# A change to a kernel

A Trainium2 kernel in raw Bass. Each change is traced through the code before it is run; then its result is given, and at the end why.

## The inputs

From the reference program:

~~~python
kernel_name = 'mk_dlrm_tower_d1_rec_r8_4579c4'
~~~

The reference program's inputs, by name, type and shape:

~~~text
dense_ctx: float32 [512, 16]
ids: int32 [512, 32]
tbl_0: float32 [12500, 256]
tbl_1: float32 [1250, 256]
tbl_2: float32 [1000, 256]
tbl_3: float32 [12500, 256]
tbl_4: float32 [1250, 256]
tbl_5: float32 [1000, 256]
tbl_6: float32 [12500, 256]
tbl_7: float32 [1250, 256]
tbl_8: float32 [1250, 256]
tbl_9: float32 [1000, 256]
tbl_10: float32 [1250, 256]
tbl_11: float32 [1250, 256]
tbl_12: float32 [1250, 256]
tbl_13: float32 [1000, 256]
tbl_14: float32 [1000, 256]
tbl_15: float32 [1250, 256]
tbl_16: float32 [1250, 256]
tbl_17: float32 [12500, 256]
tbl_18: float32 [12500, 256]
tbl_19: float32 [12500, 256]
tbl_20: float32 [1000, 256]
tbl_21: float32 [1000, 256]
tbl_22: float32 [1000, 256]
tbl_23: float32 [1250, 256]
tbl_24: float32 [1000, 256]
tbl_25: float32 [1250, 256]
tbl_26: float32 [1000, 256]
tbl_27: float32 [1250, 256]
tbl_28: float32 [1250, 256]
tbl_29: float32 [1000, 256]
tbl_30: float32 [1250, 256]
tbl_31: float32 [1000, 256]
W_top1: float32 [512, 512]
b_top1: float32 [512]
W_top2: float32 [512, 256]
b_top2: float32 [256]
W_top3: float32 [256, 1]
~~~

## The kernel

This version passes the check below. Lines that stand in the diff are not repeated here, as marked.

~~~python
import concourse.bass as bass
from concourse import mybir
from contextlib import ExitStack
FIELDS = 32
DIM = 256
BATCH = 512
CONTEXT = 16
HIDDEN1 = 512
HIDDEN2 = 256
P = 128
LANES = P // FIELDS
HALVES = DIM // P
BLOCK = P
GROUPS = BLOCK // LANES
BLOCKS = BATCH // BLOCK
PAIR = 2
PAIRS = GROUPS // PAIR
QUAD = 4
QUADS = GROUPS // QUAD
PER_QUAD = QUAD // PAIR
OCTET = 8
OCTETS = GROUPS // OCTET
PER_OCTET = OCTET // PAIR
COLS = FIELDS // (P // FIELDS)
# ... lines 25 to 35 stand in the diff
    int32 = mybir.dt.int32
    ALU = mybir.AluOpType
    ACT = mybir.ActivationFunctionType
    ctx = ExitStack()
    with ctx:
        def sb(name, shape, dt=fp32):
            return ctx.enter_context(nc.sbuf_tensor(name, shape, dt))
        def ps(name, shape):
            return ctx.enter_context(nc.psum_tensor(name, shape, fp32))
        def sem(name):
            return ctx.enter_context(nc.semaphore(name))
        ids_sb = sb("ids_sb", [P, 1 + BLOCKS * GROUPS], int32)
        rows_now = [sb(f"rows_now{half}", [P, REFILL], int32) for half in range(2)]
# ... lines 49 to 57 stand in the diff
        w3_sb = sb("w3_sb", [P, N2])
# ... lines 59 to 64 stand in the diff
        h2 = sb("h2", [P, N2, BLOCK])
        y = sb("y", [1, BATCH])
# ... lines 67 to 78 stand in the diff
        ident_set = sem("ident_set")
        gathered = [sem(f"gathered{s}") for s in range(GROUPS)]
        w1_in = sem("w1_in")
        w1c_in = sem("w1c_in")
        w2_in = sem("w2_in")
        w3_in = sem("w3_in")
# ... lines 85 to 100 stand in the diff
        y_done = sem("y_done")
# ... lines 102 to 108 stand in the diff
        stored = sem("stored")
        block = ctx.enter_context(nc.Block())
        @block.sync
        def _(sp):
            sp.dma_start(ids_sb[:, :], ids).then_inc(ids_in, 16)
            sp.dma_start(b1_sb[:, :], b1).then_inc(b1_in, 16)
            sp.dma_start(b2_sb[:, :], b2).then_inc(b2_in, 16)
            sp.dma_start(w3_sb[:, :], w3).then_inc(w3_in, 16)
            sp.dma_start(context_sb[:, :], context_t).then_inc(context_in, 16)
            sp.dma_start(w1c_sb[:, :], w1c).then_inc(w1c_in, 16)
            for i in range(W1_LOADS):
                sp.wait_ge(gathered[PAIR * (i + 1)], 16)
                planes = slice(i * COLS // W1_LOADS, (i + 1) * COLS // W1_LOADS)
                sp.dma_start(w1_sb[:, planes, :], w1[:, planes, :]).then_inc(w1_in, 16)
            sp.wait_ge(gathered[PAIR * (W1_LOADS + 1)], 16)
            sp.dma_start(w2_sb[:, :, :], w2.rearrange("(k p) m -> p k m", p=P)).then_inc(w2_in, 16)
            sp.wait_ge(y_copied, BLOCKS)
            sp.dma_start(out, y[:, :]).then_inc(stored, 16)
            sp.wait_ge(stored, 16)
        @block.gpsimd
        def _(pool):
            def gather(s):
                pool.indirect_dma_start(
                    emb[:, s, :], None, tables,
                    bass.IndirectOffsetOnAxis(ap=rows_now[s // REFILL][:, s % REFILL:s % REFILL + 1], axis=0),
                ).then_inc(gathered[s], 16)
            pool.memset(ident[:, :], 0.0).then_inc(ident_zero, 1)
            pool.wait_ge(ident_zero, 1)
            pool.affine_select(out=ident[:, :], in_=ident[:, :], compare_op=ALU.not_equal, fill=1.0,
                               base=0, pattern=[[-1, P]], channel_multiplier=1).then_inc(ident_set, 1)
            for s in range(GROUPS):
                if s % REFILL == 0:
                    pool.wait_ge(refilled[s // REFILL], 1)
                gather(s)
            with pool.Fori(1, BLOCKS) as t:
                for s in range(GROUPS):
                    if s % REFILL == 0:
                        pool.wait_ge(refilled[s // REFILL], t + 1)
                    if s % PAIR == 0:
                        pool.wait_ge(transposed, PAIRS * t + (s // PAIR + 1 - PAIRS))
# ... lines 149 to 167 stand in the diff
                for g in range(PAIR):
                    pe.wait_ge(gathered[PAIR * k + g], 16 * t + 16)
                    if g == 0 and not (first and k < 2):
                        pe.wait_ge(rest_set, PAIRS * t + (k - 1))
                    for h in range(HALVES):
                        done = nc.tensor.transpose(turned_ps[k % 2][:, g, h, :],
                                                   emb[:, PAIR * k + g, h * P:(h + 1) * P], ident[:, :])
                done.then_inc(transposed, 1)
            def dots(k, t, first_block=False):
                q, first = divmod(PAIR * k, QUAD)
                pe.wait_ge(rest_set, PAIRS * t + (k + 1))
                if first == 0 and not (first_block and q < 2):
                    pe.wait_ge(z_set, QUADS * t + (q - 1))
                for g in range(PAIR):
                    for h in range(HALVES):
                        parts_of_x = split[:, k % SPLIT_BUFS, g, h, :, :]
# ... lines 184 to 235 stand in the diff
                        done = nc.tensor.matmul(parts_ps[i][c * PART:(c + 1) * PART, :],
                                                z[:, j, q * PART:(q + 1) * PART],
                                                w1_sb[:, j, i * NARROW:(i + 1) * NARROW],
                                                start=(jj == 0), stop=(jj == COLS // PARTS - 1))
# ... lines 240 to 316 stand in the diff
            def columns(at):
                return slice(at, at + REFILL) if isinstance(at, int) else bass.ds(at, REFILL)
# ... lines 319 to 346 stand in the diff
                relu(h2[:, 0, :], h2_ps[0], b2_sb[:, 0:1]).then_inc(h2_dve, 1)
# ... lines 348 to 384 stand in the diff
            dve.wait_ge(ident_set, 1)
            nc.vector.tensor_reduce(fold[:, :], ident[:, :].rearrange("p (c s) -> p s c", c=PARTS),
                                    mybir.AxisListType.X, ALU.add).then_inc(fold_set, 1)
            dve.wait_ge(b1_in, 16)
            dve.wait_ge(b2_in, 16)
# ... lines 390 to 423 stand in the diff
                if not (first and q < 2):
                    act.wait_ge(z_set, QUADS * t + (q - 1))
                for lane in range(LANES):
                    of_lane = slice(lane * FIELDS, (lane + 1) * FIELDS)
# ... lines 428 to 465 stand in the diff
    i, j = np.triu_indices(FIELDS, k=1)
    at[(j // COLS) * FIELDS + i, j % COLS] = np.arange(len(i))
    at[(i // COLS) * FIELDS + j, i % COLS] = np.arange(len(i))
    return at
def kernel(**inputs):
    import numpy as np
    import concourse.bacc as bacc
    from concourse.bass_utils import run_bass_kernel_spmd
    tables = [np.asarray(inputs[f"tbl_{f}"]) for f in range(FIELDS)]
    first_row = np.concatenate([[0], np.cumsum([t.shape[0] for t in tables])[:-1]]).astype(np.int32)
    ids = np.asarray(inputs["ids"]).reshape(BLOCKS, OCTETS, LANES, OCTET, FIELDS)
    w1 = np.asarray(inputs["W_top1"])
    at = _pair_rows()
    w1_planes = np.zeros((P, COLS, HIDDEN1), w1.dtype)
    w1_planes[at >= 0] = w1[at[at >= 0]]
    arrays = {
        "ids": np.concatenate([np.tile(first_row, LANES).reshape(P, 1),
                               ids.transpose(2, 4, 0, 1, 3).reshape(P, BLOCKS * GROUPS)], axis=1),
        "tables": np.concatenate(tables, axis=0),
        "context_t": np.ascontiguousarray(np.asarray(inputs["dense_ctx"]).T),
        "w1": w1_planes,
        "w1c": np.ascontiguousarray(w1[-CONTEXT:]),
        "b1": np.ascontiguousarray(np.asarray(inputs["b_top1"]).reshape(N1, P).T),
        "w2": np.asarray(inputs["W_top2"]),
        "b2": np.ascontiguousarray(np.asarray(inputs["b_top2"]).reshape(N2, P).T),
        "w3": np.ascontiguousarray(np.asarray(inputs["W_top3"]).reshape(N2, P).T),
    }
    nc = bacc.Bacc("TRN2", target_bir_lowering=False, num_devices=1)
    args = [nc.dram_tensor(name, a.shape, mybir.dt.from_np(a.dtype), kind="ExternalInput").ap()
            for name, a in arrays.items()]
    out = nc.dram_tensor("y_out", (1, BATCH), mybir.dt.float32, kind="ExternalOutput").ap()
    dlrm_tower(nc, *args, out)
    r = run_bass_kernel_spmd(nc, [arrays], core_ids=[0])
    return r.results[0]["y_out"].reshape(BATCH, 1)
~~~

## The check

Each version is built for the chip and then run in the instruction-level simulator with its race detector on. The run must end, and the outputs must be finite and agree with the reference within bounds. A version can fail by a data race, a semaphore race, a deadlock, NaN or inf, wrong values, a read of memory that it has not written, or a refusal by the build. The simulator fills memory that was never written with NaN and refuses most reads of bytes that still belong to an earlier tile. The race detector takes semaphore waits and drains, with what follows from them, as order. Queue order serves between TensorE's matmuls and transposes, except in the row-tile case below; on another engine it does not order a compute instruction's write after an earlier compute instruction's read, whatever the distance. It also counts as data races, when nothing orders them, two engines on one PSUM bank and 32-partition quadrant, reads included; two matmuls from different row tiles of one tiling mode into one bank and quadrant; and two Pool instructions in which different Q7 cores both read or both write the same 16 partitions, the cores being counted from each operand's start partition. A wait on an engine's compute instruction covers its earlier compute instructions. Most reads of SBUF or PSUM bytes last written under another tensor's name are refused, padding included.

## Change 1, to the kernel above

~~~diff
--- before.py
+++ after.py
@@ -25,11 +25,11 @@
 N1 = HIDDEN1 // P
 N2 = HIDDEN2 // P
 SPLIT_BUFS = 4
-LAG = 2
 REFILL = GROUPS // 2
 PART = LANES * OCTET
 PARTS = P // PART
 NARROW = HIDDEN1 // 2
+FIRST_PARTS = PER_OCTET + 2
 W1_LOADS = 4
 def dlrm_tower(nc, ids, tables, context_t, w1, w1c, b1, w2, b2, w3, out):
     fp32 = mybir.dt.float32
@@ -49,9 +49,9 @@
         ident = sb("ident", [P, P])
         emb = sb("emb", [P, GROUPS, DIM])
         split = sb("split", [P, SPLIT_BUFS, PAIR, HALVES, 2, P], mybir.dt.float32r)
+        whole = sb("whole", [P, QUAD, HALVES, P])
         halved = sb("halved", [P, 2, QUAD, FIELDS])
         z = sb("z", [P, COLS, BLOCK])
-        z_before = sb("z_before", [P, COLS, BLOCK])
         w1_sb = sb("w1_sb", [P, COLS, HIDDEN1])
         w1c_sb = sb("w1c_sb", [CONTEXT, HIDDEN1])
         w2_sb = sb("w2_sb", [P, N1, HIDDEN2])
@@ -59,6 +59,7 @@
         b1_sb = sb("b1_sb", [P, N1])
         b2_sb = sb("b2_sb", [P, N2])
         context_sb = sb("context_sb", [CONTEXT, BATCH])
+        context_now = sb("context_now", [CONTEXT, BLOCK])
         fold = sb("fold", [P, PART])
         parts = [sb(f"parts{i}", [P, 2, NARROW]) for i in range(2)]
         h1 = sb("h1", [P, N1, BLOCK])
@@ -67,12 +68,11 @@
         turned_ps = [ps("turned_ps0", [P, PAIR, HALVES, P]), ps("turned_ps1", [P, PAIR, HALVES, P])]
         dots_ps = [ps(f"dots_ps{i}", [P, QUAD, 2, P]) for i in range(2)]
         tail_ps = [ps(f"tail_ps{i}", [P, 512]) for i in range(2)]
-        h1_ps = [tail_ps[n % 2][:, 0:BLOCK] for n in range(N1)]
+        parts_ps = [tail_ps[i][:, 0:NARROW] for i in range(2)]
+        folded_ps = [tail_ps[n // 2][:, NARROW + (n % 2) * PART:NARROW + (n % 2 + 1) * PART] for n in range(N1)]
+        late_folded_ps = [dots_ps[0][:, n, 0, 0:PART] for n in range(N1)]
         h2_ps = [tail_ps[m][:, 0:BLOCK] for m in range(N2)]
-        y_ps = tail_ps[0][0:1, BLOCK:2 * BLOCK]
-        parts_ps = [tail_ps[i][:, 0:NARROW] for i in range(2)]
-        folded_ps = [[dots_ps[q % 2][:, (n // 2) * (QUAD // 2) + n % 2, 0, 0:PART] for n in range(N1)]
-                     for q in range(OCTETS)]
+        y_ps = tail_ps[1][0:1, BLOCK:2 * BLOCK]
         ids_in = sem("ids_in")
         refilled = [sem("refilled0"), sem("refilled1")]
         ident_zero = sem("ident_zero")
@@ -85,16 +85,15 @@
         b1_in = sem("b1_in")
         b2_in = sem("b2_in")
         context_in = sem("context_in")
+        context_set = sem("context_set")
         transposed = sem("transposed")
         rounded = sem("rounded")
         rest_set = sem("rest_set")
         dotted = sem("dotted")
         halved_set = sem("halved_set")
         z_set = sem("z_set")
-        z_moved = sem("z_moved")
-        h1_done = sem("h1_done")
-        h1_dve = sem("h1_dve")
-        h1_act = sem("h1_act")
+        z_act = sem("z_act")
+        whole_set = sem("whole_set")
         h2_done = sem("h2_done")
         h2_dve = sem("h2_dve")
         h2_act = sem("h2_act")
@@ -102,7 +101,7 @@
         fold_set = sem("fold_set")
         parts_done = sem("parts_done")
         parts_set = [sem(f"parts_set{i}") for i in range(2)]
-        folded = sem("folded")
+        folded = [sem(f"folded{i}") for i in range(2)]
         folded_dve = sem("folded_dve")
         folded_act = sem("folded_act")
         y_copied = sem("y_copied")
@@ -149,19 +148,28 @@
                     if s % PAIR == 0:
                         pool.nop(nofuse=True)
                     gather(s)
-        def relu_step(k, last):
-            n, rest = (k - 4, 0) if last else divmod(k - 6, 2)
-            return n if 0 <= n < N1 and rest == 0 else None
-        def quad_step(k):
-            q, rest = divmod(k - LAG + 1, PER_QUAD)
-            return q - 1 if rest == 0 and q >= 1 else None
+        LAYER2 = FIRST_PARTS - 1
+        OUTPUT = LAYER2 + PER_OCTET
+        def octet_due(k, offset):
+            q, rest = divmod(k - FIRST_PARTS - offset, PER_OCTET)
+            return (None, None) if rest else (q % OCTETS, 1 if q < 0 else 0)
+        def due(k, offset, first, last):
+            q, back = octet_due(k, offset)
+            if q is None or k == PAIRS or (first and back) or (last and not back and q >= 2):
+                return []
+            return [(q, back)]
         def samples(t):
             return slice(t * BLOCK, (t + 1) * BLOCK) if isinstance(t, int) else bass.ds(t * BLOCK, BLOCK)
-        def octet_step(k, copy_parts, relu_folded):
-            if k in (12, 14):
-                copy_parts((k - 12) // 2)
-            if k in (13, 15):
-                relu_folded((k - 13) // 2)
+        def spread_whole(halve, lanes):
+            octet, place = divmod((QUADS - 1) * QUAD, OCTET)
+            for lane in lanes:
+                at_z = octet * PART + lane * OCTET + place
+                for c in range(P // FIELDS):
+                    at = lane * FIELDS + c * COLS
+                    dst = z[c * FIELDS:(c + 1) * FIELDS, :, at_z:at_z + QUAD]
+                    done = halve(dst.rearrange("p j g -> p g j"),
+                                 dots_ps[(QUADS - 1) % 2][lane * FIELDS:(lane + 1) * FIELDS, :, 0, at:at + COLS])
+            return done
         @block.tensor
         def _(pe):
             def transposes(k, t, first=False):
@@ -184,52 +192,26 @@
                         done = nc.tensor.matmul(dots_ps[q % 2][:, first + g, :, :], parts_of_x[:, 0, :],
                                                 parts_of_x, start=(h == 0), stop=(h == HALVES - 1))
                 done.then_inc(dotted, 1)
-            def first_layer(n, terms, before):
-                if n == 0 and 0 in terms:
-                    pe.wait_ge(z_moved, before + 1)
-                    pe.wait_ge(w1c_in, 16)
-                    pe.wait_ge(w1_in, 16 * W1_LOADS)
-                    pe.wait_ge(context_in, 16)
-                if n >= 2 and 0 in terms:
-                    pe.wait_ge((h1_dve, h1_act)[n % 2], N1 // 2 * before + n // 2)
-                for term in terms:
-                    if term < COLS:
-                        nc.tensor.matmul(h1_ps[n], w1_sb[:, term, n * P:(n + 1) * P], z_before[:, term, :],
-                                         start=(term == 0), stop=False)
-                    else:
-                        nc.tensor.matmul(h1_ps[n], w1c_sb[:, n * P:(n + 1) * P], context_sb[:, samples(before)],
-                                         start=False, stop=True).then_inc(h1_done, 1)
-            def second_layer(m):
-                pe.wait_ge(w2_in, 16)
-                for n in range(N1):
-                    done = nc.tensor.matmul(h2_ps[m], w2_sb[:, n, m * P:(m + 1) * P], h1[:, n, :],
-                                            start=(n == 0), stop=(n == N1 - 1))
-                done.then_inc(h2_done, 1)
-            def output(of):
-                pe.wait_ge(w3_in, 16)
-                for m in range(N2):
-                    pe.wait_ge((h2_dve, h2_act)[m], of + 1)
-                    done = nc.tensor.matmul(y_ps, w3_sb[:, m:m + 1], h2[:, m, :],
-                                            start=(m == 0), stop=(m == N2 - 1))
-                done.then_inc(y_done, 1)
-            def layers_step(k, t):
-                if 4 <= k < 4 + 2 * N1:
-                    n, half = divmod(k - 4, 2)
-                    first_layer(n, range(half * COLS // 2, COLS // 2 + half * (COLS // 2 + 1)), t - 1)
-                if k == 13:
-                    pe.wait_ge(h1_dve, N1 // 2 * t)
-                    pe.wait_ge(h1_act, N1 // 2 * t)
-                if k in (13, 14):
-                    second_layer(k - 13)
-                if k == 15:
-                    output(t - 1)
-            def octet_parts(q, i, t):
-                pe.wait_ge(z_set, QUADS * t + (QUADS // OCTETS) * (q + 1))
-                if q:
-                    pe.wait_ge(parts_set[i], q)
-                elif i == 0:
+            def whole_dots(groups):
+                for g in groups:
+                    for h in range(HALVES):
+                        x = whole[:, g, h, :]
+                        done = nc.tensor.matmul(dots_ps[(QUADS - 1) % 2][:, g, 0, :], x, x,
+                                                start=(h == 0), stop=(h == HALVES - 1))
+                return done
+            def octet_parts(q, i, t, first=False, elsewhere=False):
+                if i == 0:
+                    pe.wait_ge(z_set, QUADS * t + (QUADS // OCTETS) * (q + 1))
+                if q == 0 and i == 0:
+                    pe.wait_ge(context_set, t + 1)
+                if not (first and q == 0):
+                    pe.wait_ge(parts_set[i], OCTETS * t + q)
+                    if not elsewhere:
+                        pe.wait_ge((folded_dve, folded_act)[i], OCTETS * t + q)
+                if q == 0 and not first:
+                    pe.wait_ge((h2_dve, h2_act)[i], t)
+                if q == 1 and i == 1 and not first:
                     pe.wait_ge(y_copied, t)
-                at = t * BLOCK + q * PART
                 for jj in range(COLS // PARTS):
                     for c in range(PARTS):
                         j = c * (COLS // PARTS) + jj
@@ -240,77 +222,95 @@
                     for c in range(PARTS if jj == 0 else 0):
                         units = NARROW // PARTS
                         nc.tensor.matmul(parts_ps[i][c * PART:(c + 1) * PART, c * units:(c + 1) * units],
-                                         context_sb[:, at:at + PART],
+                                         context_now[:, q * PART:(q + 1) * PART],
                                          w1c_sb[:, i * NARROW + c * units:i * NARROW + (c + 1) * units],
                                          start=False, stop=False, skip_group_check=True)
                 done.then_inc(parts_done, 1)
-            def octet_fold(q, t):
-                pe.wait_ge(fold_set, 1)
-                pe.wait_ge(z_set, QUADS * t + (q + 5))
-                if q >= 2:
-                    pe.wait_ge(folded_dve, q - 1)
-                    pe.wait_ge(folded_act, q - 1)
-                for n in range(N1):
-                    i, first = divmod(n * P, NARROW)
-                    if first == 0:
-                        pe.wait_ge(parts_set[i], q + 1)
-                    done = nc.tensor.matmul(folded_ps[q][n], parts[i][:, q % 2, first:first + P], fold[:, :],
+            def octet_fold(q, i, t, to=folded_ps):
+                pe.wait_ge(parts_set[i], OCTETS * t + (q + 1))
+                for n in range(i * N1 // 2, (i + 1) * N1 // 2):
+                    done = nc.tensor.matmul(to[n], parts[i][:, q % 2, n % 2 * P:(n % 2 + 1) * P], fold[:, :],
                                             start=True, stop=True)
-                    if first + P == NARROW:
-                        done.then_inc(folded, 1)
-            def last_step(k, t):
-                if 3 <= k < 3 + N1:
-                    first_layer(k - 3, range(COLS + 1), t - 1)
-                if k == 8:
-                    pe.wait_ge(h1_dve, N1 // 2 * t)
-                    pe.wait_ge(h1_act, N1 // 2 * t)
-                if k in (8, 9):
-                    second_layer(k - 8)
-                if k == 10:
-                    output(t - 1)
-                if k in (11, 13):
-                    octet_parts((k - 11) // 2, 0, t)
-                    octet_parts((k - 11) // 2, 1, t)
-                if k in (12, 14):
-                    octet_fold((k - 12) // 2, t)
-            def last_dots(k, t):
-                if k in (12, 14):
-                    pe.wait_ge(folded_dve, (k - 10) // 2)
-                    pe.wait_ge(folded_act, (k - 10) // 2)
-                dots(k, t)
+                done.then_inc(folded[i], 1)
+            def second_layer(of):
+                pe.wait_ge(folded_dve, OCTETS * of + OCTETS)
+                for m in range(N2):
+                    for n in range(N1):
+                        if m == 0 and n == N1 // 2:
+                            pe.wait_ge(folded_act, OCTETS * of + OCTETS)
+                        done = nc.tensor.matmul(h2_ps[m], w2_sb[:, n, m * P:(m + 1) * P], h1[:, n, :],
+                                                start=(n == 0), stop=(n == N1 - 1))
+                    done.then_inc(h2_done, 1)
+            def output(of):
+                pe.wait_ge(h2_dve, of + 1)
+                pe.wait_ge(h2_act, of + 1)
+                for m in range(N2):
+                    done = nc.tensor.matmul(y_ps, w3_sb[:, m:m + 1], h2[:, m, :],
+                                            start=(m == 0), stop=(m == N2 - 1))
+                done.then_inc(y_done, 1)
+            def block_of(t, steps=PAIRS, first=False, last=False):
+                for k in range(steps):
+                    transposes(k, t, first)
+                    if k:
+                        dots(k - 1, t, first)
+                    elif not first:
+                        dots(PAIRS - 1, t - 1)
+                    if first and k == FIRST_PARTS:
+                        pe.wait_ge(fold_set, 1)
+                        pe.wait_ge(w1_in, 16 * W1_LOADS)
+                        pe.wait_ge(w1c_in, 16)
+                    for q, back in due(k, 0, first, last):
+                        octet_parts(q, 0, t - back, first)
+                    for q, back in due(k, 1, first, last):
+                        octet_parts(q, 1, t - back, first)
+                        octet_fold(q, 0, t - back)
+                    for q, back in due(k, 2, first, last):
+                        octet_fold(q, 1, t - back)
+                    if k == LAYER2 and not first:
+                        second_layer(t - 1)
+                    if k == OUTPUT and not first:
+                        pe.wait_ge(folded_act, OCTETS * t + 1)
+                        output(t - 1)
+            def whole_transposes(g, bank):
+                for h in range(HALVES):
+                    done = nc.tensor.transpose(turned_ps[bank][:, g % PAIR, h, :],
+                                               emb[:, GROUPS - QUAD + g, h * P:(h + 1) * P], ident[:, :])
+                done.then_inc(transposed, 1)
             pe.wait_ge(ident_set, 1)
-            for k in range(PAIRS):
-                transposes(k, 0, first=True)
-                if k >= LAG:
-                    dots(k - LAG, 0, first_block=True)
+            block_of(0, first=True)
+            pe.wait_ge(w2_in, 16)
+            pe.wait_ge(w3_in, 16)
             with pe.Fori(1, BLOCKS - 1) as t:
-                for k in range(PAIRS):
-                    transposes(k, t)
-                    if k < LAG:
-                        dots(k - LAG + PAIRS, t - 1)
-                    else:
-                        dots(k - LAG, t)
-                    layers_step(k, t)
+                block_of(t)
             t = BLOCKS - 1
-            for k in range(PAIRS):
-                transposes(k, t)
-                if k < LAG:
-                    dots(k - LAG + PAIRS, t - 1)
-                else:
-                    last_dots(k - LAG, t)
-                last_step(k, t)
-            last_dots(PAIRS - 2, t)
+            block_of(t, PAIRS - 3, last=True)
+            transposes(PAIRS - 3, t)
+            dots(PAIRS - 4, t)
             octet_parts(2, 0, t)
-            last_dots(PAIRS - 1, t)
+            transposes(PAIRS - 2, t)
+            dots(PAIRS - 3, t)
+            pe.wait_ge(gathered[GROUPS - 2], 16 * BLOCKS)
+            pe.wait_ge(rest_set, PAIRS * t + (PAIRS - 2))
+            whole_transposes(2, 1)
+            pe.wait_ge(whole_set, 1)
+            pe.wait_ge(z_set, QUADS * BLOCKS - 2)
+            whole_dots((0, 1)).then_inc(dotted, 1)
+            pe.wait_ge(gathered[GROUPS - 1], 16 * BLOCKS)
+            whole_transposes(3, 0)
+            pe.wait_ge(whole_set, 2)
+            whole_dots((2,))
+            pe.wait_ge(whole_set, 3)
+            whole_dots((3,)).then_inc(dotted, 1)
             octet_parts(2, 1, t)
-            octet_parts(3, 0, t)
-            octet_parts(3, 1, t)
-            octet_fold(2, t)
-            octet_fold(3, t)
-            pe.wait_ge(folded_dve, OCTETS)
-            pe.wait_ge(folded_act, OCTETS)
-            for m in range(N2):
-                second_layer(m)
+            pe.wait_ge(z_set, QUADS * BLOCKS - 1)
+            octet_fold(2, 0, t, late_folded_ps)
+            pe.wait_ge(z_act, 1)
+            octet_parts(3, 0, t, elsewhere=True)
+            octet_parts(3, 1, t, elsewhere=True)
+            octet_fold(2, 1, t, late_folded_ps)
+            octet_fold(3, 0, t)
+            octet_fold(3, 1, t)
+            second_layer(t)
             output(t)
         @block.vector
         def _(dve):
@@ -319,28 +319,34 @@
             def refill(half, at):
                 nc.vector.tensor_scalar(rows_now[half][:, :], ids_sb[:, at], ids_sb[:, 0:1], None,
                                         ALU.add).then_inc(refilled[half], 1)
-            def spread(q, t):
-                dve.wait_ge(halved_set, QUADS * t + (q + 1))
+            def spread(q, t, lanes, first=False):
                 octet, place = divmod(q * QUAD, OCTET)
-                for lane in range(LANES):
-                    first = octet * PART + lane * OCTET + place
+                if 0 in lanes:
+                    dve.wait_ge(halved_set, QUADS * t + (q + 1))
+                    if place == 0 and not first:
+                        dve.wait_ge(parts_done, 2 * OCTETS * t + (2 * (octet + 1) - 2 * OCTETS))
+                for lane in lanes:
+                    at_z = octet * PART + lane * OCTET + place
                     for c in range(P // FIELDS):
                         at = lane * FIELDS + c * COLS
                         of_lane = slice(lane * FIELDS, (lane + 1) * FIELDS)
-                        dst = z[c * FIELDS:(c + 1) * FIELDS, :, first:first + QUAD]
+                        dst = z[c * FIELDS:(c + 1) * FIELDS, :, at_z:at_z + QUAD]
                         done = nc.vector.tensor_tensor(dst.rearrange("p j g -> p g j"),
                                                        dots_ps[q % 2][of_lane, :, 1, at:at + COLS],
                                                        halved[of_lane, q % 2, :, c * COLS:(c + 1) * COLS], ALU.add)
-                done.then_inc(z_set, 1)
+                if LANES - 1 in lanes:
+                    done.then_inc(z_set, 1)
             def relu(dst, src, bias):
                 return nc.vector.tensor_scalar(dst, src, bias, 0.0, ALU.add, ALU.max)
-            def copy_parts(q):
-                dve.wait_ge(parts_done, 2 * q + 1)
+            def copy_parts(q, t):
+                dve.wait_ge(parts_done, 2 * OCTETS * t + (2 * q + 1))
                 nc.vector.tensor_copy(parts[0][:, q % 2, :], parts_ps[0]).then_inc(parts_set[0], 1)
-            def relu_folded(q):
-                dve.wait_ge(folded, 2 * q + 1)
+            def relu_folded(q, t, first=False, src=folded_ps):
+                dve.wait_ge(folded[0], OCTETS * t + (q + 1))
+                if q == 0 and not first:
+                    dve.wait_ge(h2_done, N2 * t)
                 for n in range(N1 // 2):
-                    done = relu(h1[:, n, q * PART:(q + 1) * PART], folded_ps[q][n], b1_sb[:, n:n + 1])
+                    done = relu(h1[:, n, q * PART:(q + 1) * PART], src[n], b1_sb[:, n:n + 1])
                 done.then_inc(folded_dve, 1)
             def relu_second(t):
                 dve.wait_ge(h2_done, N2 * t + 1)
@@ -348,37 +354,44 @@
             def copy_y(t):
                 dve.wait_ge(y_done, t + 1)
                 nc.vector.tensor_copy(y[:, samples(t)], y_ps).then_inc(y_copied, 1)
-            def layers_step(k, t, last):
-                n = relu_step(k, last)
-                if n is not None and n % 2 == 0:
-                    dve.wait_ge(h1_done, N1 * (t - 1) + (n + 1))
-                    relu(h1[:, n, :], h1_ps[n], b1_sb[:, n:n + 1]).then_inc(h1_dve, 1)
-                if k == (9 if last else 14):
+            def set_context(t, first):
+                if first:
+                    dve.wait_ge(context_in, 16)
+                else:
+                    dve.wait_ge(parts_done, 2 * OCTETS * t)
+                nc.vector.tensor_copy(context_now[:, :], context_sb[:, samples(t)]).then_inc(context_set, 1)
+            def layers_step(k, t, first, last):
+                for q, back in due(k, 1, first, last):
+                    copy_parts(q, t - back)
+                for q, back in due(k, 2, first, last):
+                    relu_folded(q, t - back, first)
+                if k == LAYER2 + 1 and not first:
                     relu_second(t - 1)
-                if k == (11 if last else PAIRS):
+                if k == OUTPUT + 1 and not first:
                     copy_y(t - 1)
-            def block_of(t, first=False, last=False):
-                for k in range(PAIRS + 1):
+            def block_of(t, steps=PAIRS, first=False, last=False):
+                for k in range(steps):
                     if k == PAIRS // 2 + 1 and not last:
                         refill(0, columns(t * GROUPS + (1 + GROUPS)))
-                    if k == PAIRS and not last:
+                    layers_step(k, t, first, last)
+                    if k == LAYER2:
+                        set_context(t, first)
+                    dve.wait_ge(rounded, PAIRS * t + (k + 1))
+                    parts_of_x = split[:, k % SPLIT_BUFS, :, :, :, :]
+                    nc.vector.tensor_tensor(parts_of_x[:, :, :, 1, :], turned_ps[k % 2][:, :, :, :],
+                                            parts_of_x[:, :, :, 0, :].bitcast(fp32),
+                                            ALU.subtract).then_inc(rest_set, 1)
+                    if k == PAIRS - 1 and not last:
                         refill(1, columns(t * GROUPS + (1 + GROUPS + REFILL)))
-                    if not first:
-                        layers_step(k, t, last)
-                    if last:
-                        octet_step(k, copy_parts, relu_folded)
-                    if k < PAIRS:
-                        dve.wait_ge(rounded, PAIRS * t + (k + 1))
-                        parts_of_x = split[:, k % SPLIT_BUFS, :, :, :, :]
-                        nc.vector.tensor_tensor(parts_of_x[:, :, :, 1, :], turned_ps[k % 2][:, :, :, :],
-                                                parts_of_x[:, :, :, 0, :].bitcast(fp32),
-                                                ALU.subtract).then_inc(rest_set, 1)
-                    if k == LAG - 1 and not first:
-                        spread(QUADS - 1, t - 1)
-                    if quad_step(k) == 0 and not first:
-                        dve.wait_ge(z_moved, t)
-                    if quad_step(k) is not None:
-                        spread(quad_step(k), t)
+                    q, second = divmod(k - PER_QUAD, PER_QUAD)
+                    lanes = range(second * LANES // 2, (second + 1) * LANES // 2)
+                    if last and k == steps - 2:
+                        lanes = range(LANES)
+                    if q >= 0:
+                        if not (last and k == steps - 1):
+                            spread(q, t, lanes, first)
+                    elif not first:
+                        spread(QUADS - 1, t - 1, lanes, first)
             dve.wait_ge(ids_in, 16)
             refill(0, columns(1))
             refill(1, columns(1 + REFILL))
@@ -390,34 +403,41 @@
             block_of(0, first=True)
             with dve.Fori(1, BLOCKS - 1) as t:
                 block_of(t)
-            block_of(BLOCKS - 1, last=True)
-            spread(QUADS - 1, BLOCKS - 1)
-            copy_parts(3)
-            relu_folded(2)
-            relu_folded(3)
-            relu_second(BLOCKS - 1)
-            copy_y(BLOCKS - 1)
+            t = BLOCKS - 1
+            block_of(t, PAIRS - 2, last=True)
+            copy_parts(2, t)
+            spread(QUADS - 2, t, range(LANES))
+            dve.wait_ge(dotted, PAIRS * BLOCKS)
+            spread_whole(lambda dst, src: nc.vector.tensor_scalar(dst, src, 0.5, None, ALU.mult),
+                         range(LANES // 2)).then_inc(z_set, 1)
+            relu_folded(2, t, src=late_folded_ps)
+            copy_parts(3, t)
+            relu_folded(3, t)
+            relu_second(t)
+            copy_y(t)
         @block.scalar
         def _(act):
             def relu(dst, src, bias):
                 return nc.scalar.activation(dst, src, ACT.Relu, bias=bias)
-            def copy_parts(q, i=1):
-                act.wait_ge(parts_done, 2 * q + i + 1)
-                nc.scalar.copy(parts[i][:, q % 2, :], parts_ps[i]).then_inc(parts_set[i], 1)
-            def relu_folded(q):
-                act.wait_ge(folded, 2 * q + 2)
+            def copy_parts(q, t):
+                act.wait_ge(parts_done, 2 * OCTETS * t + (2 * q + 2))
+                nc.scalar.copy(parts[1][:, q % 2, :], parts_ps[1]).then_inc(parts_set[1], 1)
+            def relu_folded(q, t, first=False, src=folded_ps):
+                act.wait_ge(folded[1], OCTETS * t + (q + 1))
+                if q == 0 and not first:
+                    act.wait_ge(h2_done, N2 * t)
                 for n in range(N1 // 2, N1):
-                    done = relu(h1[:, n, q * PART:(q + 1) * PART], folded_ps[q][n], b1_sb[:, n:n + 1])
+                    done = relu(h1[:, n, q * PART:(q + 1) * PART], src[n], b1_sb[:, n:n + 1])
                 done.then_inc(folded_act, 1)
             def relu_second(t):
                 act.wait_ge(h2_done, N2 * t + 2)
                 relu(h2[:, 1, :], h2_ps[1], b2_sb[:, 1:2]).then_inc(h2_act, 1)
-            def layers_step(k, t, last):
-                n = relu_step(k, last)
-                if n is not None and n % 2 == 1:
-                    act.wait_ge(h1_done, N1 * (t - 1) + (n + 1))
-                    relu(h1[:, n, :], h1_ps[n], b1_sb[:, n:n + 1]).then_inc(h1_act, 1)
-                if k == (10 if last else 15):
+            def layers_step(k, t, first, last):
+                for q, back in due(k, 2, first, last):
+                    copy_parts(q, t - back)
+                for q, back in due(k, 3, first, last):
+                    relu_folded(q, t - back, first)
+                if k == LAYER2 + 1 and not first:
                     relu_second(t - 1)
             def halve(q, t, first=False):
                 act.wait_ge(dotted, PAIRS * t + PER_QUAD * (q + 1))
@@ -428,38 +448,43 @@
                     done = nc.scalar.activation(halved[of_lane, q % 2, :, :], dots_ps[q % 2][of_lane, :, 0, of_lane],
                                                 ACT.Copy, scale=0.5)
                 done.then_inc(halved_set, 1)
-            def block_of(t, first=False, last=False):
-                for k in range(PAIRS + 1):
-                    if not first:
-                        layers_step(k, t, last)
-                    if last:
-                        octet_step(k, copy_parts, relu_folded)
-                    if k < PAIRS:
-                        act.wait_ge(transposed, PAIRS * t + (k + 1))
-                        if k >= SPLIT_BUFS:
-                            act.wait_ge(dotted, PAIRS * t + (k - SPLIT_BUFS + 1))
-                        nc.scalar.copy(split[:, k % SPLIT_BUFS, :, :, 0, :], turned_ps[k % 2][:, :, :, :])\
-                            .then_inc(rounded, 1)
-                    if k == LAG - 1 and not first:
-                        halve(QUADS - 1, t - 1)
-                    if k == LAG and not first:
-                        act.wait_ge(z_set, QUADS * t)
-                        nc.scalar.copy(z_before[:, :, :], z[:, :, :]).then_inc(z_moved, 1)
-                    if quad_step(k) is not None:
-                        halve(quad_step(k), t, first)
+            def block_of(t, steps=PAIRS, first=False, last=False):
+                for k in range(steps):
+                    layers_step(k, t, first, last)
+                    act.wait_ge(transposed, PAIRS * t + (k + 1))
+                    if not (first and k < SPLIT_BUFS):
+                        act.wait_ge(dotted, PAIRS * t + (k - SPLIT_BUFS + 1))
+                    nc.scalar.copy(split[:, k % SPLIT_BUFS, :, :, 0, :], turned_ps[k % 2][:, :, :, :])\
+                        .then_inc(rounded, 1)
+                    if k % PER_QUAD == 0:
+                        if k:
+                            halve(k // PER_QUAD - 1, t, first)
+                        elif not first:
+                            halve(QUADS - 1, t - 1)
+            def copy_whole(groups, bank, count):
+                act.wait_ge(transposed, count)
+                at = groups[0] % PAIR
+                nc.scalar.copy(whole[:, groups[0]:groups[0] + len(groups), :, :],
+                               turned_ps[bank][:, at:at + len(groups), :, :]).then_inc(whole_set, 1)
             act.wait_ge(b1_in, 16)
             act.wait_ge(b2_in, 16)
             block_of(0, first=True)
             with act.Fori(1, BLOCKS - 1) as t:
                 block_of(t)
-            block_of(BLOCKS - 1, last=True)
-            copy_parts(2, 0)
-            halve(QUADS - 1, BLOCKS - 1)
-            copy_parts(2, 1)
-            copy_parts(3, 1)
-            relu_folded(2)
-            relu_folded(3)
-            relu_second(BLOCKS - 1)
+            t = BLOCKS - 1
+            block_of(t, PAIRS - 2, last=True)
+            copy_whole((0, 1), 0, PAIRS * BLOCKS - 1)
+            halve(QUADS - 2, t)
+            copy_whole((2,), 1, PAIRS * BLOCKS)
+            copy_whole((3,), 0, PAIRS * BLOCKS + 1)
+            act.wait_ge(dotted, PAIRS * BLOCKS)
+            spread_whole(lambda dst, src: nc.scalar.activation(dst, src, ACT.Copy, scale=0.5),
+                         range(LANES // 2, LANES)).then_inc(z_act, 1)
+            copy_parts(2, t)
+            copy_parts(3, t)
+            relu_folded(2, t, src=late_folded_ps)
+            relu_folded(3, t)
+            relu_second(t)
 def _pair_rows():
     import numpy as np
     at = -np.ones((P, COLS), np.int64)
~~~

### Trace

1. The hunks in order.
   - Constants: LAG goes and FIRST_PARTS = 6 arrives.
   - SBUF: `whole` (4 KiB a partition) and `context_now` (0.5 KiB) arrive, `z_before` (4 KiB) goes.
   - PSUM views: parts, folded, h2 and y now share `tail_ps`; `late_folded_ps` lies in `dots_ps[0]`.
   - Semaphores: `context_set`, `z_act`, `whole_set` are new, `folded` becomes a pair, `z_moved` and `h1_*` go.
   - Helpers: `due`, `spread_whole`.
   - Tensor: every block uses octet parts and folds, and the last quad goes through `whole`.
   - Vector: half-quad spreads, `set_context`, a new tail.
   - Scalar: shorter loop, `copy_whole`, its share of the last spread.

2. Constants: LANES 4, PAIRS 16, QUADS 8, OCTETS 4, PART 32, NARROW 256, LAYER2 5, OUTPUT 9. `due` gives offset 0 at k=2 (octet 3, back 1), 6, 10, 14; offset 1 at 3, 7, 11, 15; offset 2 at 0 (octet 2, back), 4 (octet 3, back), 8, 12; offset 3 at 1, 5, 9, 13. The first block drops the back entries, the last drops octets 2 and 3 of its own. All 4 octets of a block are met once.

3. PSUM size: turned 2 banks, dots 4, tail 2, so 8. SBUF grows by 0.5 KiB net.

4. Does a tail bank meet two engines? Parts i fill `tail_ps[i]` columns 0:256. Vector copies bank 0, Scalar bank 1. `octet_fold` waits `parts_set[i]` at 4t+q+1 before writing columns 256:320 of that bank. The next `octet_parts` waits `(folded_dve, folded_act)[i]` at 4t+q, so the relu has ended. The PSUM page of the Trainium skill says a start clears bits for the bank and quadrants, not data; no partial sum is open there when a fold or another group starts.

5. Second layer at k=5 of block t: `folded_dve` 4t before bank 0, and `folded_act` 4t, met while m=0, before bank 1. `octet_parts(0, i)` waits `(h2_dve, h2_act)[i]` at t. Output at k=9 writes `y_ps` in bank 1 after `folded_act` 4t+1, the end of Scalar's read of octet 0. `octet_parts(1, 1)` at k=11 waits `y_copied` t. Scalar's next read of bank 1 needs `parts_done` of that octet. Bank 1 is serial.

6. Can those waits cycle? PE k=5 needs Scalar's k=5 layers step, which needs fold(3,1) at PE k=4. PE k=6 needs Vector's k=5 spread and context, and Vector's k=6 `relu_second`, fed by PE k=5. PE k=9 needs Scalar's k=9 relu, fed by PE k=8. PE k=3 fold(3,0) needs Vector's k=3 copy, fed by PE k=2. PE k=0 fold(2,1) needs Scalar's k=0 copy, fed by parts at the previous k=15. Every edge goes back to something already issued.

7. `context_now`: block t is written at Vector k=5 after `parts_done` 8t, the last read by octet 3 of t-1 (PE k=3). PE reads from k=6 after `context_set` t+1. Column q*32 matches the sample order octet, lane, place. The load is covered by `context_in`.

8. z: with `z_before` gone, can a spread overwrite what parts still read? Octet o of block t waits `parts_done` 8t+2(o+1)-8, both parts of that octet in t-1; the second quad follows on the same engine. For octet 3 that is 8t, reached at PE k=3, while the spread is at k=14. Quad 7 of t-1 is spread at k=0 and 1, before parts(3) at k=2, which wait `z_set` 8t.

9. dots and split: dots(k-1) at step k needs `rest_set` 16t+k, from Vector k-1. For the first pair of quad q, `z_set` 8t+q-1 means quad q-2 is spread, ended two steps earlier. Split slot reuse waits `dotted` 16t+k-3, the end of pair k-4. At t=1, k=0 that is 13, pair 12 of block 0. Closed.

10. h1, h2 and parts: relu of octet 0 waits `h2_done` 2t on both engines, so h1 is free. `relu_second(t)` waits on a matmul issued after output(t-1); the TensorE page says matmuls complete in program order, so h2 is free too. `parts[i][:, q % 2]` is refilled after parts of q, issued after the fold of q-2.

11. Refills: `refill(0)` at k=9 follows `rounded` for pair 8, hence gathers 0 to 17; `refill(1)` now follows the subtract of k=15, hence all gathers. Row buffers are free.

12. Last block, t=3. PE runs k 0..12, Vector and Scalar 0..13. Vector at k=12 (steps-2) spreads all lanes of quad 5 and skips at k=13, so `z_set` is 30, as `octet_parts(2, 0)` needs. `transposes(14)` makes `transposed` 63, whole group 30 makes 64, group 31 makes 65; `copy_whole` waits 63, 64, 65. Group 30 takes `turned_ps[1]` after `rest_set` 62, pair 13. Group 31 takes `turned_ps[0]` after `whole_set` 1, Scalar's copy of groups 28 and 29. Each group read has its `gathered` wait of 64.

13. `dotted`: dots(13) gives 62, which `halve(6)` needs; whole dots give 63 and 64. They write `dots_ps[1]` after `z_set` 30, so quad 5 has been read. Scalar's order copy, halve, copy, copy agrees with PE: group 31's transpose needs only `whole_set` 1.

14. `spread_whole`: Vector reads partitions 0-63 of `dots_ps[1]`, Scalar 64-127, so different quadrants. Is Scalar's write of z ordered after earlier readers and writers? `dotted` 64 follows PE's octet 3 of block 2, which had waited for Vector's writes. Half the full product at (i,j) and (j,i) sums to the whole, as half hi·hi plus hi·lo does. Every operand is PSUM to SBUF in fp32, 32 partitions at a quadrant start: legal on both.

15. Late folds: n=0,1 lie in the first bank of `dots_ps[0]`, n=2,3 in the second, from column 512 on. fold(2,0) waits `z_set` 31, quad 6 spread, and so Scalar's halve of it too. Parts(3) wait `z_set` 32 and `z_act` 1, and `parts_set[i]` 15; skipping `folded` is safe, since octet 2 is folded elsewhere and octet 1's relu was waited for at parts(2). Vector: `relu_folded(2)` needs fold(2,0), already issued; `copy_parts(3)` then feeds fold(3,0). Scalar: `copy_parts(3)` needs parts(3,1), which needs `copy_parts(2)`. No cycle.

16. First block: `fold_set`, `w1_in` and `w1c_in` are waited at k=6, before parts; w2 and w3 before the loop.

17. Weighing: no fault was met. The riskiest access is the late fold into `dots_ps[0]`, closed by `pe.wait_ge(z_set, QUADS * BLOCKS - 1)`; next is Scalar's write into z, closed by `pe.wait_ge(z_act, 1)`. The forecast is a pass.

Verdict before the run: it passes the check (chance of passing: 88 in 100).

### Result

The version passed the check.

## Why change 1 passed

A near version failed with a data race:

~~~text
PsumBankConflict: PSUM bank conflict (core 0): Activation READ(tail_ps1) and the earlier PE WRITE(tail_ps1) both use PSUM bank 7, partitions 0-31, and nothing orders them: the earlier instruction is PE instruction #999 and engine Activation is only synchronized with PE instructions through #998.
Prior Instruction I-1503 :  PE Matmult wait:S[h2_dve]>=4 out=[dt.float32@tail_ps1_set+128:[[512, 1], [1, 128]]] in=[dt.float32@h2_set:[[256, 128], [1, 128]], dt.float32@w3_sb_set:[[2, 128], [1, 1]]] start_tensor_calc=True stop_tensor_calc=False tile_size=(128, 32) tile_position=(0, 0) 
[cut]
~~~

From that version to this one:

~~~diff
--- before.py
+++ after.py
@@ -243,6 +243,7 @@
                     done.then_inc(h2_done, 1)
             def output(of):
+                pe.wait_ge(h2_dve, of + 1)
+                pe.wait_ge(h2_act, of + 1)
                 for m in range(N2):
-                    pe.wait_ge((h2_dve, h2_act)[m], of + 1)
                     done = nc.tensor.matmul(y_ps, w3_sb[:, m:m + 1], h2[:, m, :],
                                             start=(m == 0), stop=(m == N2 - 1))
~~~

The easiest place to break is bank 1 of the tail. The change moves `y_ps` to `tail_ps[1][0:1, BLOCK:2 * BLOCK]`, next to `h2_ps[1]` (columns 0 to 127), which Scalar reads in `relu(h2[:, 1, :], h2_ps[1], b2_sb[:, 1:2])`. The first output matmul must therefore come after that read, although its operand `h2[:, 0, :]` comes from Vector. `pe.wait_ge(h2_act, of + 1)` before the loop over `m` gives this order.

The near version waited per `m`, so the `m == 0` matmul had only `h2_dve`. Its message shows this: `wait:S[h2_dve]>=4`, out `tail_ps1_set+128`, against an Activation read of bank 7, partitions 0-31. The read is likely `relu_second`; its instruction is cut. The value 4 means `of` = 3, the final `output(t)`. Inside the blocks, `pe.wait_ge(folded_act, OCTETS * t + 1)` precedes `output(t - 1)`, and Scalar issues that relu after `relu_second`, so those calls were covered. The tail has no such wait.

The old kernel could wait per `m` because its `y_ps` lay in `tail_ps[0]`, whose h2 half Vector reads. The rule, two engines on one bank and quadrant, is in the check, and the Trainium skill's PSUM page gives it as a hardware collision.

The trace in hindsight. Step 5 came nearest: it placed `y_ps` in bank 1 and ordered the output at k=9 by `folded_act` 4t+1. It did not treat the final `output(t)`, which has no `folded_act` wait, and no step quotes `pe.wait_ge(h2_act, of + 1)`, the line that decides there. Step 17 named the late fold and Scalar's write into z as riskiest instead. The recounted values hold, among them `z_set` 30, `dotted` 62 to 64, `transposed` 63 to 65 and `parts_set` 15. The pass settles, for the simulator, the doubts about waits in a cycle, the late folds and the z reuse.

To carry over. When a PSUM view moves into a bank that another engine reads, check that the first write there waits for that engine's last read, even where the operand comes from elsewhere, and check the final call outside the loop separately.
